# A change to a kernel

A Trainium2 kernel in raw Bass. Each change is traced through the code before it is run; then its result is given, and at the end why.

## The inputs

The reference program's inputs, by name, type and shape:

~~~text
L0_attn_a_hidden_states: float32 [4, 1024, 128]
L0_attn_a_attention_mask: int32 [4, 256]
L0_attn_a_ln_attn_g: float32 [128]
L0_attn_a_ln_attn_b: float32 [128]
L0_attn_a_Wq: float32 [128, 128]
L0_attn_a_bq: float32 [128]
L0_attn_a_Wk: float32 [128, 128]
L0_attn_a_bk: float32 [128]
L0_attn_a_Wv: float32 [128, 128]
L0_attn_a_bv: float32 [128]
L0_attn_a_ln_conv_g: float32 [128]
L0_attn_a_ln_conv_b: float32 [128]
L0_attn_a_conv_w: float32 [128, 32, 4]
L0_attn_a_conv_b: float32 [128]
L0_attn_a_ln_boom_g: float32 [128]
L0_attn_a_ln_boom_b: float32 [128]
L0_attn_a_Wb: float32 [512, 128]
L0_attn_a_bb: float32 [512]
L0_attn_a_Wu: float32 [128, 512]
L0_attn_a_bu: float32 [128]
L0_attn_b_w_in: float32 [384, 128]
L0_attn_b_w_out: float32 [128, 128]
L0_ffn_Wg: float32 [8, 128, 512]
L0_ffn_Wu: float32 [8, 128, 512]
L0_ffn_Wd: float32 [8, 512, 128]
~~~

## The kernel

This version passes the check below. Parts that the changes do not touch are left out, as marked.

~~~python
from contextlib import ExitStack
import concourse.bass as bass
import numpy as np
from concourse import mybir
F32 = mybir.dt.float32
F32R = mybir.dt.float32r
BF16 = mybir.dt.bfloat16
I32 = mybir.dt.int32
BF16_NP = mybir.dt.np(BF16)
ALU = mybir.AluOpType
ACT = mybir.ActivationFunctionType
AX = mybir.AxisListType
P = 128
D = 128
B, S = 4, 1024
TOK = B * S
NT = 512
TILES = TOK // NT
SUB = NT // P
BLK = S // P
# ... lines 21 to 24 left out
CH = EXPERTS * FFN // P
WCOLS = EXPERTS * FFN
HEADS, HD = 16, 8
HG = 4
NG = HEADS // HG
UNITS = B * NG
PARTS = 3
PAIRS = [(0, 0), (0, 1), (0, 2), (1, 0), (1, 1), (2, 0)]
QK_ROWS = len(PAIRS) * HD
AL_ROWS = 12
K1 = QK_ROWS + AL_ROWS
K2 = K1 + PARTS
HALF = P // 2
# ... lines 38 to 43 stand in the diff
    return [(0, 1)] if 2 * w <= NT else [(0,), (1,)]
# ... lines 45 to 50 stand in the diff
        + [(0, i, 0, hps) for i in range(SUB) for hps in in_turns((i + 1) * P)])
JOB_WIDTH = [NT if c > kc else (i % SUB + 1) * P for c, i, kc, _ in JOBS]
JOBS_C1 = sum(1 for job in JOBS if job[0] == 1)
JOBS_KC1 = sum(1 for job in JOBS if job[2] == 1)
assert len(JOBS) == NG_S
PROJECT_STEPS, PROJECT_FROM = 9, 1
JOBS_BESIDE = [0, 4, 4, 4, 3, 3, 2, 0, 0]
RING = 3
STORED = 16 * 8
NEG = -1e30
AT = {"tok": (0, 1), "T1": (2, 4), "copy": (2, 4), "conv": (5, 6), "a1": (6, 7), "T5": (7, 8),
# ... lines 62 to 75 left out
T_Q, T_K, T_V, T_BOOM, T_DOWN, T_CONV, T_IN, T_OUT = 0, 1, 2, 3, 7, 11, 15, 18
T_COUNT = 19
def build(nc, ap):
    x_in, out = ap["hidden"], ap["out"]
    with ExitStack() as ctx:
        def sb(name, shape, dt=F32, stack=ctx):
            return stack.enter_context(nc.sbuf_tensor(name, shape, dt))
        def sem(name):
            return ctx.enter_context(nc.semaphore(name))
        x = sb("x", [P, (SUB + TOK // P) * P])
        w_hi = [sb(f"w_hi{m}", [P, WCOLS], F32R) for m in range(3)]
        w_lo = [sb(f"w_lo{m}", [P, WCOLS], F32R) for m in range(3)]
# ... lines 88 to 94 stand in the diff
        wout = sb("wout", [P, D])
        half = sb("half", [P, B * BLK])
        eps = sb("eps", [P, B * BLK])
        zeros = sb("zeros", [P, B * BLK])
        zcol = sb("zcol", [P, 1])
        fence = sb("fence", [P, 1])
        st = sb("st", [P, SUB, 6])
        mv = sb("mv", [P, SUB, 2])
        lnw = sb("lnw", [P, 2, SUB])
        ntok = sb("ntok", [P, NT])
        ps = ctx.enter_context(nc.psum_tensor("ps", [P, 8, NT], F32))
# ... lines 106 to 110 left out
        mpart = sb("mpart", [MROWS, PARTS, P], BF16)
# ... lines 112 to 118 left out
        with ExitStack() as one:
            q2, k2 = (sb(n, [P, 2, S], BF16, one) for n in ("qs2", "ks2"))
            v_tok = sb("v_tok", [P, BLK, D], F32, one)
            rl = sb("rl", [P, SUB, HG], F32, one)
# ... lines 123 to 127 left out
        with ExitStack() as two:
            wt = sb("wt", [P, T_IN * P], F32, two)
            rinv = sb("rinv", [P, S], F32, two)
            a0T = sb("a0T", [P, S], F32, two)
            hT = sb("hT", [P, TAPS - 1 + S], F32, two)
            h2T = sb("h2T", [P, S], F32, two)
            work = sb("work", [P, 4, S], F32, two)
            a0_tok, hc_tok, cq, pq = (work[:, i, :] for i in range(4))
            gel = work[:].rearrange("p i (a n) -> p (i a) n", n=NT)
            stx = sb("stx", [P, B * BLK, 6], F32, two)
            mvx = sb("mvx", [P, B * BLK, 2], F32, two)
            tmpx = sb("tmpx", [P, 4, B * BLK], F32, two)
            lnx = sb("lnx", [P, 4, B * BLK], F32, two)
            lns = sb("lns", [P, 4, BLK], F32, two)
            sta = sb("sta", [P, BLK, 6], F32, two)
            mva = sb("mva", [P, BLK, 2], F32, two)
            lna = sb("lna", [P, 4, BLK], F32, two)
            raw1 = [sb(f"raw1{m}", [P, S], F32, two) for m in range(3)]
        raw = (raw0, raw1)
        with ExitStack() as two:
            q0, k0 = (sb(n, [P, 2, S], BF16, two) for n in ("qs0", "ks0"))
            q1, k1 = (sb(n, [P, 2, S], BF16, two) for n in ("qs1", "ks1"))
            with ExitStack() as gg:
                qkp = sb("qkp", [P, RING, 2, PARTS, NT], BF16, gg)
                qkr = sb("qkr", [P, 2, 2, NT], F32, gg)
                v_out = sb("v_out", [P, RING, NT], F32, gg)
                ntok2 = sb("ntok2", [P, NT], F32, gg)
                xp_hi = sb("xp_hi", [P, NT], F32R, gg)
                xp_lo = sb("xp_lo", [P, NT], F32R, gg)
# ... lines 157 to 163 stand in the diff
        md = nc.dram_tensor("md", (4, PARTS, MROWS, P), BF16, kind="Internal").ap()
        names = """x_loaded x_rest_loaded small_loaded zeros pool_setup conv_loaded
            wraw_T wt_ready par_T par_ready rinv_ready
            raw_loaded0 raw_loaded1 split_hi split_lo
            a_stx a_mvx a_lnx a_lns a_pool a_tokd a_toka a_T a_copyD a_hT a_conv a_a1 a_T5 a_st5 a_mv5
            a_n5 a_T7 a_h2 a_q a_k a_v a_cumq a_meanq a_kq a_cumk a_meank a_vq a_a2 a_T9 a_st9 a_mv9
            a_n9 a_T10 a_h3 a_up a_hid0 a_hid1 a_gel a_dn a_y a_T13 a_x1 stored""".split()
        s = {n: sem(n) for n in names}
        FF_NAMES = "st mv rs norm xT xhi xlo gate up silu prod hhi hlo dn y_done y_out yT xadd".split()
        FS = [{n: sem(f"ff{layer}_{n}") for n in FF_NAMES} for layer in range(2)]
# ... lines 174 to 180 stand in the diff
        def bank(n):
            return ps[:, n, :]
        def xs(blk, n=1):
            return x[:, bass.ds(blk * P + NT, n * P)]
        def col(r):
            return par[:, r:r + 1]
        def W(slot, n=1):
            return wt[:, slot * P:(slot + n) * P]
        x_blk = x_in.rearrange("b s d -> (b s) d").rearrange("(n p) d -> p n d", p=P)
        o_blk = out.rearrange("b s d -> (b s) d").rearrange("(n p) d -> p n d", p=P)
        SMALL_ROWS = [("ln_conv_g", R_CONV_G), ("ln_conv_b", R_CONV_B), ("conv_b", R_CONV_BIAS),
# ... lines 192 to 211 left out
        def store_qkv(sp, t):
            done, tok = G[f"stored{t % RING}"], slice(t * NT, (t + 1) * NT)
            sp.wait_ge(G["third"], t * 2 + 2)
            sp.wait_ge(G["second"], t * 2 + 2)
            sp.wait_ge(G["first"], t * 2 + 2)
            for m, (i, rows) in [(0, (0, slice(0, 3))), (0, (1, slice(3, 5))), (0, (2, slice(5, 6))),
                                 (1, (0, slice(0, 4, 3))), (1, (0, slice(5, 6))), (1, (1, slice(1, 5, 3))),
                                 (1, (2, slice(2, 3)))]:
                copies = len(range(len(PAIRS))[rows])
                sp.dma_start(qkd[m].rearrange("r f t -> f r t")[:, rows, tok],
                             qkp[:, t % RING, m, i, :].unsqueeze(1).to_broadcast([P, copies, NT])).then_inc(done, 16)
            sp.wait_ge(G["vcopy"], t + 1)
            sp.dma_start(vd.rearrange("(n p) d -> p n d", p=P)[:, t * SUB:(t + 1) * SUB, :],
                         v_out[:, t % RING, :].rearrange("p (n d) -> p n d", d=D)).then_inc(done, 16)
# ... lines 226 to 231 stand in the diff
                for c in (1, 0):
                    tok, at = slice(b * S + c * NT, b * S + (c + 1) * NT), slice(c * NT, (c + 1) * NT)
                    got = T[f"loaded{slot}{c}"]
                    for e in range(2):
                        r, hs = e * HALF, slice(g * HG + 2 * e, g * HG + 2 * e + 2)
                        for m, dst in ((0, qs[slot]), (1, ks[slot])):
                            sp.dma_start(dst[r:r + QK_ROWS, :, at],
                                         qkd[m].rearrange("r (d h) t -> (r d) h t", h=HEADS)[:, hs, tok]).then_inc(got, 16)
                        sp.dma_start(qs[slot][r + QK_ROWS:r + K1, :, at], ap["al_q"][:, hs, at]).then_inc(got, 16)
                        sp.dma_start(ks[slot][r + QK_ROWS:r + K2, :, at], ap["al_k"][:, hs, at]).then_inc(got, 16)
            def load_v(b):
                sp.dma_start(v_tok[:], vd.rearrange("(n p) d -> p n d", p=P)[:, b * BLK:(b + 1) * BLK, :]
                             ).then_inc(T["v_loaded"], 16)
            sp.dma_start(later[:], ap["later"]).then_inc(T["later_loaded"], 16)
            for t in range(TILES):
                if t == TILES - 1:
                    sp.wait_ge(FS[0]["xadd"], TILES + 1)
                    load_v(0)
                    load_unit(2)
                store_qkv(sp, t)
                if t == 1:
                    sp.wait_ge(G["stored0"], STORED)
                    sp.wait_ge(G["stored1"], STORED)
                    load_unit(0)
# ... lines 256 to 268 stand in the diff
                if m < 2:
                    to, src = to.rearrange("p (d h) -> p h d", h=HEADS), src.rearrange("p (h d) -> p h d", h=HEADS)
                yield to, src
        def ring(n, k, job):
            at = (2 * (n * NG_S + k) + job) % 3
            return ps[:, 2 * at:2 * at + 2, :]
        def beside(k):
            return ps[:, 2 * (k % 2):2 * (k % 2) + 2, :]
        def heads(buf, hps, w):
            return buf[:, :, 0:len(hps) * w].rearrange("p e (a w) -> p e a w", w=w)
        def part(t, m, i):
            return qkp[:, t % RING, m, i, :]
        @block.sync
        def _(sp):
            for b in range(B):
                sp.dma_start(x[:, (SUB + b * BLK) * P:(SUB + b * BLK + BLK) * P].rearrange("p (n d) -> p n d", d=D),
                             x_blk[:, b * BLK:(b + 1) * BLK, :]).then_inc(s["x_loaded" if b == 0 else "x_rest_loaded"], 16)
            load_matrices(sp)
            for r in range(4):
                if r >= 2:
                    sp.wait_ge(s["split_lo"], (r - 1) * 3)
                for m in range(3):
                    n = 2 if m < 2 else BLK
                    sp.dma_start(raw[r % 2][m][:, :].rearrange("p (n f) -> p n f", n=n),
                                 ffn_src[m][:, r * n:(r + 1) * n, :]).then_inc(s[f"raw_loaded{r % 2}"], 16)
            attention_loads(sp)
            with sp.Fori(0, TILES) as t:
                sp.wait_ge(FS[1]["xadd"], t + 2)
                sp.dma_start(o_blk[:, bass.ds(t * SUB, SUB), :],
                             xs(t * SUB, SUB).rearrange("p (n d) -> p n d", d=D)).then_inc(s["stored"], 16)
            sp.wait_ge(s["stored"], 16 * TILES)
        @block.gpsimd
        def _(pool):
# ... lines 302 to 308 left out
            setup(g.affine_select(out=ident[:], in_=ident[:], compare_op=ALU.not_equal, fill=1.0, base=0,
                                  pattern=[[-1, P]], channel_multiplier=1))
            setup(g.memset(half[:], -0.5))
            setup(g.memset(eps[:], EPS))
            setup(g.memset(zeros[:], 0.0))
# ... lines 314 to 321 left out
            def late_setup():
                setup(g.iota(rinv[:].bitcast(I32), pattern=[[1, S]], base=1, channel_multiplier=0))
            def norms_of_input(lo, hi):
                pool.wait_ge(s["a_mvx"], hi)
                done = [10 if lo else 0]
                def link(ins):
                    done[0] += 1
                    ins.then_inc(s["a_lnx"], 1)
                    pool.wait_ge(s["a_lnx"], done[0])
                e, h, z = eps[:, lo:hi], half[:, lo:hi], zeros[:, lo:hi]
# ... lines 332 to 344 left out
            def inner_norm(base, got, n_got, u):
                sl, one = slice(u * SUB, (u + 1) * SUB), slice(0, SUB)
                pool.wait_ge(got, n_got)
                done = [0]
                def link(ins):
                    done[0] += 1
                    ins.then_inc(s["a_pool"], 1)
                    pool.wait_ge(s["a_pool"], base + done[0])
                link(g.tensor_tensor(lna[:, 0, sl], mva[:, sl, 1], eps[:, one], ALU.add))
                link(g.tensor_tensor(lna[:, 1, sl], lna[:, 0, sl], half[:, one], ALU.pow))
                link(g.tensor_tensor(lna[:, 2, sl], mva[:, sl, 0], lna[:, 1, sl], ALU.mult))
                link(g.tensor_tensor(lna[:, 3, sl], zeros[:, one], lna[:, 2, sl], ALU.subtract))
# ... lines 357 to 374 left out
            for p in range(2 * CH):
# ... lines 376 to 378 left out
                if p in SPLIT_AT[:3]:
                    r = SPLIT_AT.index(p)
# ... lines 381 to 386 left out
            def rstd4(f, n0, mv=mv, lnw=lnw):
                g.tensor_tensor(lnw[:, 0, :], mv[:, :, 1], eps[:, 0:SUB], ALU.add).then_inc(f["rs"], 1)
                pool.wait_ge(f["rs"], n0 + 1)
                g.tensor_tensor(lnw[:, 1, :], lnw[:, 0, :], half[:, 0:SUB], ALU.pow).then_inc(f["rs"], 1)
            def project_step(t, r):
# ... lines 392 to 394 left out
                if r == 8:
                    for m in range(2):
                        pool.wait_ge(G["second"], t * 2 + m + 1)
                        g.tensor_tensor(part(t, m, 2), qkr[:, t % 2, m, :], part(t, m, 1),
# ... lines 399 to 414 left out
                    if p == NORM_AT[0]:
                        norm(TILES - 1)
                    if p >= PROJECT_FROM:
                        project_step(*divmod(p - PROJECT_FROM, PROJECT_STEPS))
            ffn_beside_sequences(FS[0])
            def attention():
                for r in range(PROJECT_STEPS):
                    project_step(TILES - 1, r)
                wait_stored(pool)
                g.memset(vp[:], 0.0).then_inc(T["init"], 1)
# ... lines 425 to 431 stand in the diff
            def transpose4(dst, src):
                for j in range(SUB):
                    mm = pe.transpose(dst[:, j * P:(j + 1) * P], src[:, j * P:(j + 1) * P], ident[:])
                return mm
            def sequence_step(b, p, first=False):
                for u in range(2):
                    dst, sl = bank(5 + u), slice(u * NT, (u + 1) * NT)
                    if p == AT["T1"][u]:
                        pe.wait_ge(s["a_tokd"], b * BLK + SUB * (u + 1))
                        pe.wait_ge(s["a_toka"], b * BLK + SUB * (u + 1))
# ... lines 442 to 448 left out
                    if p == AT["conv"][u]:
# ... lines 450 to 452 left out
                        for k in range(TAPS):
                            mm = pe.matmul(dst, W(T_CONV + k), hT[:, u * NT + k:u * NT + k + NT],
                                           start=(k == 0), stop=(k == TAPS - 1))
                        mm.then_inc(s["a_conv"], 1)
                    if p == AT["T5"][u]:
                        pe.wait_ge(s["a_a1"], b * 2 + u + 1)
                        transpose4(dst, a0T[:, sl]).then_inc(s["a_T5"], 1)
                    if p == AT["T7"][u]:
                        pe.wait_ge(s["a_n5"], b * BLK + SUB * (u + 1))
                        transpose4(dst, a0_tok[:, sl]).then_inc(s["a_T7"], 1)
                    if p == AT["q"][u]:
# ... lines 464 to 466 left out
                        pe.matmul(dst, W(T_Q), h2T[:, sl], start=True, stop=True).then_inc(s["a_q"], 1)
# ... lines 468 to 473 left out
                    if p == AT["v"][u]:
                        pe.wait_ge(s["a_cumq"], b * 2 + u + 1)
                        pe.matmul(dst, W(T_V), h2T[:, sl], start=True, stop=True).then_inc(s["a_v"], 1)
                    if p == AT["T9"][u]:
# ... lines 478 to 480 left out
                        transpose4(dst, a0T[:, sl]).then_inc(s["a_T9"], 1)
                    if p == AT["T10"][u]:
                        pe.wait_ge(s["a_n9"], b * BLK + SUB * (u + 1))
                        transpose4(dst, a0_tok[:, sl]).then_inc(s["a_T10"], 1)
# ... lines 485 to 495 left out
                    for c in range(4):
                        if p == DOWN_AT[u * 4 + c]:
# ... lines 498 to 500 left out
                            mm = pe.matmul(dst, W(T_DOWN + c), gel[:, u * 4 + c, :], start=(c == 0), stop=(c == 3))
                            if c == 3:
                                mm.then_inc(s["a_dn"], 1)
                    if p == AT["T13"][u]:
                        pe.wait_ge(s["a_y"], b * 2 + u + 1)
                        transpose4(dst, a0T[:, sl]).then_inc(s["a_T13"], 1)
# ... lines 507 to 511 left out
            for t in range(T_COUNT):
# ... lines 513 to 517 left out
                mm = pe.transpose(bank(t // 4)[:, (t % 4) * P:(t % 4 + 1) * P], src, ident[:])
            mm.then_inc(s["wraw_T"], 1)
# ... lines 520 to 524 left out
            def project_step(t, r):
# ... lines 526 to 530 left out
                if r == 5:
                    pe.wait_ge(G["xlo"], t + 1)
                    for m in range(2):
                        w, dst = slice(m * D, (m + 1) * D), bank(5 + m)
                        if m and t:
                            pe.wait_ge(G["rest"], t * 2)
                        pe.matmul(dst, win_hi[:, w], xp_hi[:], start=True, stop=False)
                        pe.matmul(dst, win_hi[:, w], xp_lo[:], start=False, stop=False)
                        pe.matmul(dst, win_lo[:, w], xp_hi[:], start=False, stop=True).then_inc(G["qk"], 1)
                if r == 7:
                    w = slice(2 * D, 3 * D)
                    pe.wait_ge(G["rest"], t * 2 + 1)
                    for j in range(SUB):
# ... lines 544 to 546 left out
                        mm = pe.matmul(bank(5)[:, tok], xp_hi[:, tok], win_lo[:, w], start=False, stop=True)
                    mm.then_inc(G["v"], 1)
            def ffn(f, sequences):
                def gate_up(h, c):
                    w = slice(c * P, (c + 1) * P)
                    for m, sig in ((0, "gate"), (1, "up")):
                        dst = bank(2 * m + c % 2)
                        pe.matmul(dst, w_hi[m][:, w], xn_hi[:, h, :], start=True, stop=False)
                        pe.matmul(dst, w_hi[m][:, w], xn_lo[:, h, :], start=False, stop=False)
                        pe.matmul(dst, w_lo[m][:, w], xn_hi[:, h, :], start=False, stop=True).then_inc(f[sig], 1)
                def down(h, c):
                    w = slice(c * P, (c + 1) * P)
                    dst = bank(4)
                    pe.matmul(dst, w_hi[2][:, w], h_hi[:, c % 2, :], start=(c == 0), stop=False)
                    pe.matmul(dst, w_hi[2][:, w], h_lo[:, c % 2, :], start=False, stop=False)
                    mm = pe.matmul(dst, w_lo[2][:, w], h_hi[:, c % 2, :], start=False, stop=(c == CH - 1))
                    mm.then_inc(f["y_done"] if c == CH - 1 else f["dn"], 1)
# ... lines 564 to 590 left out
                if sequences:
                    pe.wait_ge(f["norm"], SUB)
                    transpose4(bank(7), ntok).then_inc(f["xT"], 1)
                pe.wait_ge(f["xlo"], 1)
                gate_up(0, 0)
                gate_up(0, 1)
                with pe.Fori(0, TILES // 2 - 1) as i:
                    pair(i, False)
                pair(TILES // 2 - 1, True)
                pe.wait_ge(f["y_out"], TILES + 1)
                transpose4(bank(7), yS).then_inc(f["yT"], 1)
# ... lines 602 to 613 stand in the diff
                    w, diag = JOB_WIDTH[k], c == kc
                    for a, hp in enumerate(hps):
                        dst = [buf[:, e, a * w:(a + 1) * w] for e in range(2)]
                        for e in range(2):
                            r = slice(e * HALF, e * HALF + K1)
# ... lines 619 to 651 stand in the diff
                def result_T(n, c):
                    pe.wait_ge(T["o_out"], n * 2 + 2 - c)
                    transpose4(bank(7), ntok).then_inc(T["oT"], 1)
                def context_T(b, u):
                    pe.wait_ge(T["ctx"], b * (2 * NG) + 2 * NG)
                    if u == 1:
                        pe.wait_ge(T["xadd"], b * 2 + 1)
                    transpose4(bank(7), ctxt[:, u * SUB:(u + 1) * SUB, :].rearrange("p j d -> p (j d)")
                               ).then_inc(T["cT"], 1)
                def project_out(b, u):
                    pe.wait_ge(T["c_out"], b * 2 + u + 1)
                    for j in range(SUB):
                        mm = pe.matmul(bank(7)[:, j * P:(j + 1) * P], ctxT[:, j * P:(j + 1) * P],
                                       wout[:], start=True, stop=True)
                    mm.then_inc(T["proj"], 1)
                def unit(n):
                    b, g = divmod(n, NG)
                    more = n < UNITS - 1
                    for k, (st, hps) in enumerate(TURNS):
                        for c in range(2):
                            if k == FIRST_OF_C[c]:
# ... lines 673 to 678 stand in the diff
                                pe.wait_ge(T[f"loaded{nxt}{1 if k == 0 else 0}"], ((n + 1) // SLOTS + 1) * LOADS)
# ... lines 680 to 691 stand in the diff
                            else:
# ... lines 693 to 706 stand in the diff
                            elif g == 0:
                                pe.wait_ge(T["xadd"], b * 2)
                            else:
# ... lines 710 to 716 stand in the diff
                                pe.wait_ge(T["ctx"], n * 2)
                            result_T(n, 1)
                    if not more:
                        pe.wait_ge(T["ctx"], n * 2 + 1)
                        pe.wait_ge(FS[1]["norm"], SUB)
                        transpose4(bank(7), ntok).then_inc(FS[1]["xT"], 1)
                pe.wait_ge(T["later_loaded"], 16)
                k = 0
                for r in range(PROJECT_STEPS):
                    project_step(TILES - 1, r)
                    for _ in range(JOBS_BESIDE[r]):
                        if k in (0, JOBS_KC1):
                            pe.wait_ge(T[f"loaded0{1 if k == 0 else 0}"], LOADS)
                        if k >= 2:
                            pe.wait_ge(T["reduced"], k - 1)
                        take_max(k, 0, beside(k))
                        k += 1
                    if r == 5:
                        pe.wait_ge(FS[0]["xadd"], TILES + 1)
                        pe.wait_ge(T["combined"], 1)
                        maxima_T(1)
                pe.wait_ge(G["vcopy"], TILES)
                pe.wait_ge(G["rest"], TILES * 2)
# ... lines 740 to 746 stand in the diff
                    context_T(B - 1, u)
                    project_out(B - 1, u)
                pe.wait_ge(T["xadd"], B * 2)
            pe.wait_ge(s["split_lo"], 12)
            ffn(FS[0], True)
            attention()
            ffn(FS[1], False)
        @block.scalar
        def _(act):
            a = nc.scalar
            load_rows(act)
            def small_matrices():
# ... lines 759 to 762 left out
                for dst, src in w_in_blocks(win_hi):
                    a.copy(dst, src).then_inc(s["wt_ready"], 1)
                a.copy(wout[:], bank(4)[:, 2 * P:3 * P]).then_inc(s["wt_ready"], 1)
                act.wait_ge(s["par_ready"], 1)
            def sequence_step(b, p, first=False):
                for u in range(2):
# ... lines 769 to 782 left out
                    for name, got, done in (("norm5", "a_pool", "a_n5"), ("norm9", "a_pool", "a_n9")):
                        if p == AT[name][u]:
                            act.wait_ge(s[got], b * 16 + 4 * u + (4 if name == "norm5" else 12))
                            for j in blocks:
                                a.activation(a0_tok[:, j * P:(j + 1) * P], src[:, (j % SUB) * P:(j % SUB + 1) * P],
                                             ACT.Identity, bias=lna[:, 3, j:j + 1],
                                             scale=lna[:, 1, j:j + 1]).then_inc(s[done], 1)
                    for name, got, done, bias, scale in (("h2", "a_T7", "a_h2", R_ATTN_B, R_ATTN_G),
                                                         ("h3", "a_T10", "a_h3", R_BOOM_B, R_BOOM_G)):
                        if p == AT[name][u]:
                            act.wait_ge(s[got], b * 2 + u + 1)
                            a.activation(h2T[:, sl], src, ACT.Identity, bias=col(bias),
                                         scale=col(scale)).then_inc(s[done], 1)
                    if u == 0 and p in UP_AT[0:4]:
                        n = UP_AT.index(p)
# ... lines 798 to 804 left out
            for p in range(2 * CH):
# ... lines 806 to 808 left out
                if p in SPLIT_AT:
                    r = SPLIT_AT.index(p)
# ... lines 811 to 813 left out
            def project_step(t, r):
# ... lines 815 to 817 left out
                if r == 5:
                    if t >= RING:
                        act.wait_ge(G[f"stored{t % RING}"], STORED * (t // RING))
                    for m in range(2):
                        act.wait_ge(G["qk"], t * 2 + m + 1)
                        a.activation(part(t, m, 0), bank(5 + m), ACT.Copy,
# ... lines 824 to 827 left out
                if r == 8:
                    for m in range(2):
                        act.wait_ge(G["rest"], t * 2 + m + 1)
                        a.copy(part(t, m, 1), qkr[:, t % 2, m, :]).then_inc(G["second"], 1)
# ... lines 832 to 869 left out
            def attention():
                def place_values(b, g):
                    act.wait_ge(T["v_loaded"], b * 16 + 16)
                    a.copy(vp[:, g % 2, :, :, 0:HD],
                           v_tok[:, :, g * HG * HD:(g + 1) * HG * HD].rearrange("p j (h d) -> p j h d", h=HG)
                           ).then_inc(T["vp"], 1)
                def result_out(n, c):
                    at = n * 2 + 1 - c
                    act.wait_ge(T["pv"], at + 1)
                    if at:
                        act.wait_ge(T["oT"], at)
                    a.copy(ntok[:], bank(6)).then_inc(T["o_out"], 1)
                def context_out(b, u):
                    act.wait_ge(T["cT"], b * 2 + u + 1)
# ... lines 884 to 935 stand in the diff
                for u in range(2):
                    context_out(B - 1, u)
            ffn(FS[0], True)
            attention()
            ffn(FS[1], False)
        @block.vector
        def _(dve):
            v = nc.vector
            v.memset(zcol[:], 0.0).then_inc(s["zeros"], 1)
            dve.wait_ge(s["zeros"], 1)
            def parameters():
# ... lines 947 to 949 left out
                for (dst, src), (hi, _) in zip(w_in_blocks(win_lo), w_in_blocks(win_hi)):
                    v.tensor_tensor(dst, src, hi.bitcast(F32), ALU.subtract).then_inc(s["wt_ready"], 1)
# ... lines 952 to 956 left out
            def norm_steps(f, st=st, mv=mv, lnw=lnw, ntok=ntok):
                def stats4(t, n0):
                    for j in range(SUB):
                        v.bn_stats(st[:, j, :], xs(t * SUB + j)).then_inc(f["st"], 1)
                    dve.wait_ge(f["st"], n0 + SUB)
                    v.memset(fence[:], 0.0)
                    for j in range(SUB):
                        v.bn_aggr(mv[:, j, :], st[:, j, :]).then_inc(f["mv"], 1)
# ... lines 965 to 1079 left out
            def project_step(t, r):
# ... lines 1081 to 1090 left out
                if r in (6, 7):
# ... lines 1092 to 1095 left out
                    v.scalar_tensor_tensor(qkr[:, t % 2, m, :], bank(5 + m), SCALE if m == 0 else 1.0,
                                           part(t, m, 0), ALU.mult, ALU.subtract).then_inc(G["rest"], 1)
# ... lines 1098 to 1152 left out
            def attention():
                def reduce_job(k, buf, base):
                    c, i, kc, hps = JOBS[k]
                    to = (negp[:, kc, :] if c == 1 else negm[:, 0, :]).rearrange("p (e a n) -> p e a n", e=2, a=2)
                    dve.wait_ge(T["job"], base + (k + 1))
                    v.tensor_reduce(to[:, :, hps[0]:hps[-1] + 1, i % SUB], heads(buf, hps, JOB_WIDTH[k]),
                                    AX.X, ALU.max, negate=True).then_inc(T["reduced"], 1)
                    if k == JOBS_C1 - 1:
                        dve.wait_ge(T["reduced"], base + JOBS_C1)
                        v.tensor_tensor(negm[:, 1, :], negp[:, 0, :], negp[:, 1, :], ALU.min).then_inc(T["combined"], 1)
                def split_max(e):
                    src = bank(7)[0:MROWS, 0:P]
                    if e:
                        dve.wait_ge(T["m_stored"], e * 16)
                    dve.wait_ge(T["mT"], e + 1)
                    v.tensor_copy(mpart[:, 0, :], src).then_inc(T["m_parts"], 1)
                    dve.wait_ge(T["m_parts"], e * 3 + 1)
                    v.tensor_tensor(mres[:], src, mpart[:, 0, :], ALU.subtract).then_inc(T["m_split"], 1)
                    dve.wait_ge(T["m_split"], e + 1)
                    v.tensor_copy(mpart[:, 1, :], mres[:]).then_inc(T["m_parts"], 1)
                    dve.wait_ge(T["m_parts"], e * 3 + 2)
                    v.tensor_tensor(mpart[:, 2, :], mres[:], mpart[:, 1, :],
                                    ALU.subtract).then_inc(T["m_parts"], 1)
                def normalise(n, g, c):
                    src = bank(7).rearrange("p (t h w) -> p t h w", t=SUB, h=HG)
                    at = n * 2 + 1 - c
                    dve.wait_ge(T["oT"], at + 1)
                    v.reciprocal(rl[:], src[:, :, :, HD]).then_inc(T["onorm"], 1)
                    dve.wait_ge(T["onorm"], at + 1)
                    v.tensor_tensor(
                        ctxt[:, c * SUB:(c + 1) * SUB, g * HG * HD:(g + 1) * HG * HD].rearrange(
                            "p t (h d) -> p t h d", h=HG),
                        src[:, :, :, 0:HD], rl[:].unsqueeze(3).to_broadcast([P, SUB, HG, HD]),
                        ALU.mult).then_inc(T["ctx"], 1)
                def add_projection(b, u):
                    dve.wait_ge(T["proj"], b * 2 + u + 1)
                    v.tensor_tensor(xs(b * BLK + u * SUB, SUB), xs(b * BLK + u * SUB, SUB), bank(7),
                                    ALU.add).then_inc(T["xadd"], 1)
                def unit(n):
                    b, g = divmod(n, NG)
                    more = n < UNITS - 1
                    for k in range(NG_S):
                        if more:
# ... lines 1196 to 1210 stand in the diff
                k = 0
                for r in range(PROJECT_STEPS):
                    project_step(TILES - 1, r)
                    for _ in range(JOBS_BESIDE[r]):
                        reduce_job(k, beside(k), 0)
                        k += 1
                    if r == 5:
                        split_max(0)
                for n in range(UNITS):
                    unit(n)
                first_norm(FS[1], 5)
                normalise(UNITS - 1, NG - 1, 0)
                for u in range(2):
                    add_projection(B - 1, u)
# ... lines 1225 to 1237 left out
def bf16_parts(a, n):
    parts, rest = [], np.asarray(a, np.float64)
    for _ in range(n):
        p = rest.astype(BF16_NP)
        parts.append(p)
        rest = rest - p.astype(np.float64)
    return parts
def alibi_rows():
    slope = (2.0 ** (-8.0 / HEADS * (np.arange(HEADS, dtype=np.float32) + 1.0))).astype(np.float32)
    pos = np.arange(S)
    cut = [(pos // P * P).astype(BF16_NP), (pos % P).astype(BF16_NP)]
    k_rows = np.ones((AL_ROWS + PARTS, HEADS, S), BF16_NP)
    q_rows = np.zeros((AL_ROWS, HEADS, S), BF16_NP)
    r = 0
    for c in cut:
        for p in bf16_parts(slope, PARTS):
            k_rows[r], q_rows[r] = c[None, :], p[:, None]
            k_rows[r + 1], q_rows[r + 1] = -p[:, None], c[None, :]
# ... lines 1256 to 1269 stand in the diff
    from concourse.bass_utils import run_bass_kernel_spmd
    nc = bacc.Bacc("TRN2", target_bir_lowering=False, num_devices=1)
    arrays, aps = {}, {}
    for short, name in NAMES.items():
        arrays[f"in_{short}"] = np.ascontiguousarray(inputs["L0_" + name])
    arrays["in_al_k"], arrays["in_al_q"] = alibi_rows()
    arrays["in_later"] = later_steps()
    for name, a in arrays.items():
        aps[name[3:]] = nc.dram_tensor(name, a.shape, mybir.dt.from_np(a.dtype), kind="ExternalInput").ap()
    aps["out"] = nc.dram_tensor("out_0", (B, S, D), F32, kind="ExternalOutput").ap()
# ... lines 1280 to 1282 left out
~~~

## The check

Each version is built for the chip and then run in the instruction-level simulator with its race detector on. The run must end, and the outputs must be finite and agree with the reference within bounds. A version can fail by a data race, a semaphore race, a deadlock, NaN or inf, wrong values, a read of memory that it has not written, or a refusal by the build. The simulator fills memory that was never written with NaN and refuses most reads of bytes that still belong to an earlier tile. The race detector takes semaphore waits and drains, with what follows from them, as order. Queue order serves between TensorE's matmuls and transposes, except in the row-tile case below; on another engine it does not order a compute instruction's write after an earlier compute instruction's read, whatever the distance. It also counts as data races, when nothing orders them, two engines on one PSUM bank and 32-partition quadrant, reads included; two matmuls from different row tiles of one tiling mode into one bank and quadrant; and two Pool instructions in which different Q7 cores both read or both write the same 16 partitions, the cores being counted from each operand's start partition. A wait on an engine's compute instruction covers its earlier compute instructions. Most reads of SBUF or PSUM bytes last written under another tensor's name are refused, padding included.

## Change 1, to the kernel above

~~~diff
--- before.py
+++ after.py
@@ -38,6 +38,7 @@
 MROWS = HG * SUB
 SCALE = float(np.float32(1.0) / np.sqrt(np.float32(HD)))
 SLOTS = 3
+PR = 3
 STEPS = [(c, j) for c in (1, 0) for j in range(SUB * c + SUB)]
 WIDTH = [(c + 1) * NT - max(c * NT, j * P) for c, j in STEPS]
 def in_turns(w):
@@ -45,6 +46,7 @@
 TURNS = [(st, hps) for st in range(len(STEPS)) for hps in in_turns(WIDTH[st])]
 NG_S = len(TURNS)
 TURNS_TO = [sum(1 for st, _ in TURNS if st <= last) for last in range(len(STEPS))]
+MASKED = [st for st, (c, j) in enumerate(STEPS) if j >= c * SUB]
 FIRST_OF_C = {1: 0, 0: TURNS_TO[2 * SUB - 1]}
 JOBS = ([(1, i, 1, hps) for i in range(SUB, 2 * SUB) for hps in in_turns((i - SUB + 1) * P)]
         + [(1, i, 0, hps) for i in range(SUB, 2 * SUB) for hps in in_turns(NT)]
@@ -88,7 +90,7 @@
         xn_hi = sb("xn_hi", [P, 2, NT], F32R)
         xn_lo = sb("xn_lo", [P, 2, NT], F32R)
         ident = sb("ident", [P, P])
-        later = sb("later", [P, 2, 2, P + HALF], BF16)
+        later = sb("later", [P, 3, P + HALF], BF16)
         par = sb("par", [P, PAR_ROWS])
         win_hi = sb("win_hi", [P, 3 * D], F32R)
         win_lo = sb("win_lo", [P, 3 * D], F32R)
@@ -157,7 +159,7 @@
             vp = sb("vp", [P, 2, BLK, HG, 32], F32, two)
             ctxt = sb("ctxt", [P, BLK, D], F32, two)
             ctxT = sb("ctxT", [P, NT], F32, two)
-            pr = sb("pr", [P, 2, HG, NT], F32, two)
+            pr = sb("pr", [P, PR, HG, NT], F32, two)
             qs, ks = (q0, q1, q2), (k0, k1, k2)
         qkd = [nc.dram_tensor(n, (len(PAIRS), D, TOK), BF16, kind="Internal").ap() for n in ("qd", "kd")]
         vd = nc.dram_tensor("vd", (TOK, D), F32, kind="Internal").ap()
@@ -174,7 +176,7 @@
         PREP_NAMES = "st mv rs norm xT xhi xlo qk v first rest second third vcopy stored0 stored1 stored2".split()
         G = {n: sem(f"prep_{n}") for n in PREP_NAMES}
         ATT_NAMES = """init v_loaded loaded00 loaded01 loaded10 loaded11 loaded20 loaded21 m_loaded0 m_loaded1 vp
-            later_loaded scores exp pv o_out oT onorm ctx job reduced combined mT m_split
+            later_loaded scores exp masked pv o_out oT onorm ctx job reduced combined mT m_split
             m_parts m_stored cT c_out proj xadd""".split()
         T = {n: sem(f"att_{n}") for n in ATT_NAMES}
         block = ctx.enter_context(nc.Block())
@@ -226,6 +228,16 @@
         def wait_stored(engine):
             for slot in range(RING):
                 engine.wait_ge(G[f"stored{slot}"], STORED * len(range(slot, TILES, RING)))
+        def maxima_out(q, e):
+            q.wait_ge(T["m_parts"], e * 3 + 3)
+            q.dma_start(md[e % 4].rearrange("i r q -> r i q"), mpart[:]).then_inc(T["m_stored"], 16)
+        def maxima_in(q, e, n, c):
+            q.wait_ge(T["m_stored"], e * 16 + 16)
+            rows = md[e % 4].rearrange("i (e a n) q -> e i a (n q)", e=2, a=2)
+            for half in range(2):
+                r = half * HALF
+                q.dma_start(qs[n % SLOTS][r + K1:r + K2, :, c * NT:(c + 1) * NT], rows[half]
+                            ).then_inc(T[f"m_loaded{c}"], 16)
         def attention_loads(sp):
             def load_unit(n):
                 b, g, slot = n // NG, n % NG, n % SLOTS
@@ -256,13 +268,18 @@
                 if t == 2:
                     load_unit(1)
             wait_stored(sp)
-            for n in range(1, UNITS):
-                if n + 2 < UNITS:
+            for n in range(UNITS):
+                if n and n + 2 < UNITS:
                     sp.wait_ge(T["scores"], n * NG_S)
                     load_unit(n + 2)
                 if n % NG == NG - 2 and n // NG + 1 < B:
                     sp.wait_ge(T["vp"], n + 2)
                     load_v(n // NG + 1)
+                maxima_out(sp, n * 2 + 1)
+                maxima_in(sp, n * 2 + 1, n, 0)
+                if n + 1 < UNITS:
+                    maxima_out(sp, n * 2 + 2)
+                    maxima_in(sp, n * 2 + 2, n + 1, 1)
         def w_in_blocks(dst):
             for m, src in enumerate((bank(3)[:, 3 * P:4 * P], bank(4)[:, 0:P], bank(4)[:, P:2 * P])):
                 to = dst[:, m * D:(m + 1) * D]
@@ -425,7 +442,15 @@
                 pool.wait_ge(T["init"], 1)
                 g.memset(vp[:, :, :, :, HD:HD + 1], 1.0).then_inc(T["init"], 1)
                 pool.wait_ge(T["init"], 2)
+            def mask_step(n, st):
+                pool.wait_ge(T["exp"], n * NG_S + TURNS_TO[st])
+                seen = pr[:, st % PR, :, HALF:P]
+                g.affine_select(out=seen, in_=seen, compare_op=ALU.is_ge, fill=0.0, base=HALF,
+                                pattern=[[0, HG], [1, HALF]], channel_multiplier=-1).then_inc(T["masked"], 1)
             attention()
+            for n in range(UNITS):
+                for st in MASKED:
+                    mask_step(n, st)
             ffn(FS[1])
         @block.tensor
         def _(pe):
@@ -602,12 +627,12 @@
                 if not sequences:
                     pe.wait_ge(f["xadd"], TILES + 1)
             def attention():
-                def hide_later(dst, job):
-                    for hf in range(2):
+                def hide_later(dst, tables):
+                    for at, n in enumerate(tables):
                         for e in range(2):
                             r = slice(e * HALF, (e + 1) * HALF)
-                            mm = pe.matmul(dst[e][:, hf * HALF:(hf + 1) * HALF], later[r, job, hf, 0:P],
-                                           later[r, job, hf, P:P + HALF], start=False, stop=hf == 1)
+                            mm = pe.matmul(dst[e][:, at * HALF:(at + 1) * HALF], later[r, n, 0:P],
+                                           later[r, n, P:P + HALF], start=False, stop=n == tables[-1])
                     return mm
                 def take_max(k, slot, buf):
                     c, i, kc, hps = JOBS[k]
@@ -619,33 +644,35 @@
                             mm = pe.matmul(dst[e], qs[slot][r, hp, i * P:(i + 1) * P],
                                            ks[slot][r, hp, kc * NT:kc * NT + w], start=True, stop=not diag)
                         if diag:
-                            mm = hide_later([d[:, w - P:w] for d in dst], 1)
+                            mm = hide_later([d[:, w - P:w] for d in dst], (0, 1))
                     mm.then_inc(T["job"], 1)
                 def maxima_T(c):
                     pe.transpose(bank(7)[0:MROWS, 0:P], negm[:, c, :], ident[:]).then_inc(T["mT"], 1)
                 def scores(n, k):
                     st, hps = TURNS[k]
                     c, j = STEPS[st]
-                    slot, w, q0, diag = n % SLOTS, WIDTH[st], max(c * NT, j * P), j >= c * SUB
+                    slot, w, q0 = n % SLOTS, WIDTH[st], max(c * NT, j * P)
                     buf = ring(n, k, 0)
                     for a, hp in enumerate(hps):
                         dst = [buf[:, e, a * w:(a + 1) * w] for e in range(2)]
                         for e in range(2):
                             r = slice(e * HALF, e * HALF + K2)
                             mm = pe.matmul(dst[e], ks[slot][r, hp, j * P:(j + 1) * P], qs[slot][r, hp, q0:q0 + w],
-                                           start=True, stop=not diag)
-                        if diag:
-                            mm = hide_later([d[:, 0:P] for d in dst], 0)
+                                           start=True, stop=st not in MASKED)
+                        if st in MASKED:
+                            mm = hide_later([d[:, 0:HALF] for d in dst], (2,))
                     mm.then_inc(T["scores"], 1)
                 def weigh(n, st):
                     c, j = STEPS[st]
                     q0 = max(c * NT, j * P) - c * NT
                     pe.wait_ge(T["exp"], n * NG_S + TURNS_TO[st])
+                    if st in MASKED:
+                        pe.wait_ge(T["masked"], n * len(MASKED) + MASKED.index(st) + 1)
                     if j == 0 and n * 2 + 1 - c > 0:
                         pe.wait_ge(T["o_out"], n * 2 + 1 - c)
                     for h in range(HG):
                         mm = pe.matmul(ps[32 * h:32 * h + 32, 6, q0:NT], vp[:, n % 2, j, h, :],
-                                       pr[:, st % 2, h, 0:NT - q0], start=(j == 0),
+                                       pr[:, st % PR, h, 0:NT - q0], start=(j == 0),
                                        stop=(j == SUB * c + SUB - 1))
                     if j == SUB * c + SUB - 1:
                         mm.then_inc(T["pv"], 1)
@@ -673,6 +700,11 @@
                                 pe.wait_ge(T[f"m_loaded{c}"], n * 32 + 32)
                         pe.wait_ge(T["reduced"], (n + 1) * NG_S + (k - 1 if n or k else 0) if more else (n + 1) * NG_S)
                         scores(n, k)
+                        if k == 0:
+                            pe.wait_ge(T["vp"], n + 1)
+                        for m, done in ((n, k), (n - 1, k + NG_S)):
+                            if m >= 0 and done - 1 in TURNS_TO:
+                                weigh(m, TURNS_TO.index(done - 1))
                         if more:
                             nxt = (n + 1) % SLOTS
                             if k in (0, JOBS_KC1):
@@ -680,12 +712,6 @@
                             if n * NG_S + k:
                                 pe.wait_ge(T["exp"], n * NG_S + k)
                             take_max(k, nxt, ring(n, k, 1))
-                        if k == 0 and n:
-                            weigh(n - 1, len(STEPS) - 1)
-                        if k and TURNS[k - 1][0] != st:
-                            if k == TURNS_TO[0]:
-                                pe.wait_ge(T["vp"], n + 1)
-                            weigh(n, TURNS[k - 1][0])
                         if k == 2:
                             if n:
                                 pe.wait_ge(T["ctx"], n * 2 - 1)
@@ -693,14 +719,14 @@
                                 pe.wait_ge(T["m_split"], 1)
                             pe.wait_ge(T["reduced"], (n + 1) * NG_S)
                             maxima_T(0)
-                        if k == 4 and n:
+                        if k == 5 and n:
                             pe.wait_ge(T["m_split"], n * 2 + 2)
                             result_T(n - 1, 0)
                         if g == 0 and n:
-                            if k in (6, 10):
-                                context_T(b - 1, (k - 6) // 4)
-                            if k in (8, 12):
-                                project_out(b - 1, (k - 8) // 4)
+                            if k in (7, 10):
+                                context_T(b - 1, (k - 7) // 3)
+                            if k in (9, 12):
+                                project_out(b - 1, (k - 9) // 3)
                         if k == 14 and more:
                             if n == 0:
                                 pe.wait_ge(T["m_split"], 2)
@@ -710,7 +736,7 @@
                                 pe.wait_ge(T["ctx"], n * 2)
                             pe.wait_ge(T["combined"], n + 2)
                             maxima_T(1)
-                        if k == 17:
+                        if k == 18:
                             if more:
                                 pe.wait_ge(T["m_split"], n * 2 + 3)
                             else:
@@ -740,7 +766,8 @@
                 wait_stored(pe)
                 for n in range(UNITS):
                     unit(n)
-                weigh(UNITS - 1, len(STEPS) - 1)
+                for st in (len(STEPS) - 2, len(STEPS) - 1):
+                    weigh(UNITS - 1, st)
                 pe.wait_ge(FS[1]["xlo"], 1)
                 result_T(UNITS - 1, 0)
                 for u in range(2):
@@ -884,52 +911,34 @@
                     if u == 1:
                         act.wait_ge(T["proj"], b * 2 + 1)
                     a.copy(ctxT[:], bank(7)).then_inc(T["c_out"], 1)
-                def maxima_out(e):
-                    act.wait_ge(T["m_parts"], e * 3 + 3)
-                    act.dma_start(md[e % 4].rearrange("i r q -> r i q"), mpart[:]).then_inc(T["m_stored"], 16)
-                def maxima_in(e, n, c):
-                    act.wait_ge(T["m_stored"], e * 16 + 16)
-                    rows = md[e % 4].rearrange("i (e a n) q -> e i a (n q)", e=2, a=2)
-                    for half in range(2):
-                        r = half * HALF
-                        act.dma_start(qs[n % SLOTS][r + K1:r + K2, :, c * NT:(c + 1) * NT], rows[half]
-                                      ).then_inc(T[f"m_loaded{c}"], 16)
                 def unit(n):
                     b, g = divmod(n, NG)
                     more = n < UNITS - 1
                     for k, (st, hps) in enumerate(TURNS):
                         w = WIDTH[st]
                         act.wait_ge(T["scores"], n * NG_S + k + 1)
-                        a.activation(pr[:, st % 2, :, :].rearrange("p (e a) q -> p e a q", e=2)[
+                        a.activation(pr[:, st % PR, :, :].rearrange("p (e a) q -> p e a q", e=2)[
                                          :, :, hps[0]:hps[-1] + 1, 0:w],
                                      heads(ring(n, k, 0), hps, w), ACT.Exp).then_inc(T["exp"], 1)
                         if k == 0 and n == 0:
                             act.wait_ge(T["init"], 2)
                             place_values(0, 0)
-                        if k == 1 and n:
+                        if k == 2 and n:
                             result_out(n - 1, 0)
                         if k == 3 and more:
                             place_values((n + 1) // NG, (n + 1) % NG)
-                        if k == 5:
-                            maxima_out(n * 2 + 1)
-                        if k == 8:
-                            maxima_in(n * 2 + 1, n, 0)
-                        if g == 0 and n and k in (7, 11):
-                            context_out(b - 1, (k - 7) // 4)
-                        if k == 15:
+                        if g == 0 and n and k in (8, 11):
+                            context_out(b - 1, (k - 8) // 3)
+                        if k == 16:
                             result_out(n, 1)
-                        if k == 16 and more:
-                            maxima_out(n * 2 + 2)
-                        if k == NG_S - 1 and more:
-                            maxima_in(n * 2 + 2, n + 1, 1)
                         if k == NG_S - 1 and not more:
                             act.wait_ge(FS[1]["xT"], 1)
                             a.copy(xn_hi[:, 0, :], bank(7)).then_inc(FS[1]["xhi"], 1)
                 for r in range(PROJECT_STEPS):
                     project_step(TILES - 1, r)
                     if r == 7:
-                        maxima_out(0)
-                maxima_in(0, 0, 1)
+                        maxima_out(act, 0)
+                maxima_in(act, 0, 0, 1)
                 for n in range(UNITS):
                     unit(n)
                 result_out(UNITS - 1, 0)
@@ -1196,15 +1205,15 @@
                             reduce_job(k, ring(n, k, 1), (n + 1) * NG_S)
                         if k == 3:
                             split_max(n * 2 + 1)
-                        if k == 5 and n:
+                        if k == 6 and n:
                             normalise(n - 1, (g - 1) % NG, 0)
-                        if g == 0 and n and k in (9, 14):
-                            add_projection(b - 1, (k - 9) // 5)
+                        if g == 0 and n and k in (10, 13):
+                            add_projection(b - 1, (k - 10) // 3)
                         if k == 15 and more:
                             split_max(n * 2 + 2)
                         if k == 15 and not more:
                             first_norm(FS[1], 0)
-                        if k == 18:
+                        if k == 19:
                             normalise(n, g, 1)
                             if not more:
                                 first_norm(FS[1], 3)
@@ -1256,14 +1265,13 @@
             r += 2
     return k_rows, q_rows
 def later_steps():
-    out = np.zeros((P, 2, 2, P + HALF), BF16_NP)
+    out = np.zeros((P, 3, P + HALF), BF16_NP)
     p, line = np.arange(P)[:, None] % HALF, np.arange(P)[None, :]
     for hf in range(2):
         part = line[:, hf * HALF:(hf + 1) * HALF]
-        r = p + hf * HALF + 1
-        out[:, 0, hf, 0:P], out[:, 0, hf, P:] = line >= r, NEG * (part < r)
         r = p + hf * HALF
-        out[:, 1, hf, 0:P], out[:, 1, hf, P:] = line < r, NEG * (part >= r)
+        out[:, hf, 0:P], out[:, hf, P:] = line < r, NEG * (part >= r)
+    out[:, 2, 0:P], out[:, 2, P:] = line >= p + 1, NEG * (line[:, 0:HALF] < p + 1)
     return out
 def kernel(**inputs):
     import concourse.bacc as bacc
~~~

### Trace

1. Hunks in order.
- `PR = 3`: `pr` gets three slots. `MASKED` lists the diagonal steps.
- `later` becomes [P,3,192]. `pr` becomes [P,3,4,512]. New semaphore `masked`.
- `maxima_out`/`maxima_in` take a queue. SP issues them for e >= 1, and the SP loop starts at n = 0.
- Pool: `mask_step`, an `affine_select` on `pr[:, st % PR, :, HALF:P]`.
- PE: `hide_later` takes tables. `scores` hides only 64 columns. `weigh` waits on `masked` and runs one turn later. Bank 7 users shift in k.
- ACT and DVE: matching shifts in k. `later_steps`: three tables.

2. Constants. c=1 widths are 512 for j=0..4, then 384, 256, 128; c=0 widths are 512, 384, 256, 128. `TURNS_TO` = [2,4,6,8,10,12,13,14,16,18,19,20], NG_S = 20, `MASKED` = [4..11]. Jobs: 6 with c=1,kc=1 and 8 with c=1,kc=0, so JOBS_C1 = 14. `FIRST_OF_C[0]` = 14.

3. Space. The `gg` group is 18432 + 8192 + 6144 + 2048 + 4096 = 38912 bytes. The group after it is vp 8192 + ctxt 4096 + ctxT 2048 + pr 24576 = 38912. The peak does not move, and `later` shrinks by 384 bytes. Slot 2 of `pr` now overlays the end of `v_out`, `ntok2` and `xp_*`. Its first write is exp(0,4), after scores on a PE queue that has passed its last `project_step` and `wait_stored(pe)`. Closed.

4. Are the mask values right? Table 2 sums over r in 0..63 the product (key >= r+1) * NEG * (q < r+1). For q < 64 and key > q, r = q contributes; for key <= q nothing does. Columns 64..127 keep 64 + i - p >= 0, which is key <= query. Future keys there pass through Exp unmasked. ALiBi adds at most 63 * 0.707, about 45, above the permitted maximum, so overflow near 88 would need a large q·k gap. `fill=0.0` then replaces the value. Pool touches SBUF only, and all operands start at partition 0.

5. `pr` reuse. weigh(st) runs at turn TURNS_TO[st]+1. The next exp into that slot starts at turn TURNS_TO[st+2], at least TURNS_TO[st]+2. st 5: weigh at 13, next writer at 14. st 10: weigh at k=0 of the next unit, writer st 1 at k=2. ACT waits on `scores`, which covers the earlier weigh, and weigh has waited on `masked`. All three accesses are ordered.

6. `vp`. place_values(n+1) at ACT k=3 overwrites the slot weigh(n-1,11) reads at PE k=1. ACT has waited for scores(n,3), issued after that weigh. Ordered.

7. Maxima on SP. split_max(1) waits `m_stored` >= 16 before raising `m_parts`, so SP's e=1 increment follows ACT's e=0 increment. ACT is past its own wait, since scores(0,0) needs `m_loaded1`. At n=2 SP waits `vp` >= 4, met at ACT k=3 of that unit, well before PE needs `m_loaded0` at k=14. No cycle.

8. Bank 7 at n=4:
- k=2 maxima_T(0), DVE k=3; k=5 result_T after `m_split`, DVE k=6.
- k=7 context_T after `ctx` 8, ACT k=8; k=9 project_out, DVE k=10.
- k=10 context_T waits `xadd` 1. DVE reaches it because take_max(10) comes earlier in PE's k=10. Then ACT k=11, PE k=12, DVE k=13.
- k=14 maxima_T(1) waits `xadd` 2; k=18 result_T after `m_split`.
Each handover has a wait.

9. Could the end deadlock? Pool enters `ffn(FS[1])` only after mask_step(15,11), which needs `exp` 320. PE's wait on `FS[1]["norm"]` stands under `if not more:` outside the k loop, so scores(15,19) is already issued. ACT's `xT` wait follows exp(15,19). No cycle.

10. Scores and job banks when `more` holds. `ring` uses `(2 * (n * NG_S + k) + job) % 3`. scores K reuses the pair of job K-2, which the `reduced` wait covers. Job K reuses the pair of scores K-1, which `pe.wait_ge(T["exp"], n * NG_S + k)` covers. Closed for n = 0..14.

11. And at n = 15, with no jobs? The `exp` wait beside take_max stands under `if more:` and disappears. scores(15,k) then reuses the pair of scores(15,k-3), so PE needs `exp` >= 300 + k - 2 first. For k=0, 2*300 % 3 = 0: banks 0 and 1. For k=3, 606 % 3 = 0: banks 0 and 1 again. `exp` >= 301 is required before scores(15,3).
PE waits in unit 15 before scores(15,3):
- k=0: `m_loaded1`, `reduced` 320, `vp` 16, then weigh(14,10): `exp` 299 and `masked` 119.
- k=1: `reduced` 320, then weigh(14,11): `exp` 300 and `masked` 120.
- k=2: no weigh, since 1 is not in `TURNS_TO`; `ctx` 29 and `reduced` 320, both DVE work of unit 14.
- k=3: `reduced` 320, then scores.
None follows exp(15,0). `scores` holds no wait itself, and weigh(15,0), with its `exp` 302, comes after `scores(n, k)` in the same turn.

12. Did the removed lines supply it? The old `if k and TURNS[k - 1][0] != st` ran weigh(15,0) at k=2, waiting `exp` 302 before scores(15,3). Delaying weigh by one turn removed that protection.

13. More places. scores(15,5) needs 303: weigh(15,0) at k=3 waits `o_out` 30, which ACT raises after exp(15,2), so it is covered. scores(15,7) needs 305, but the latest wait is 304 at k=5; exp(15,4) remains open. The fault repeats in that unit.

14. Finding. In the last unit, matmuls write banks 0 and 1, all quadrants, while ACT's exp of turn 0 may still read them. The Trainium skill's PSUM page says TensorE and ScalarE on one bank and quadrant collide, and that the hardware does not arbitrate. The missing order is fixed in the program. Masking, space, bank 7 and SP order close. The forecast is a data race at scores(15,3) against exp(15,0).

Verdict before the run: it fails with a data race (chance of passing: 5 in 100).

### Result

The version failed with a data race.

~~~text
PsumBankConflict: PSUM bank conflict (core 0): PE WRITE(ps) and the earlier Activation READ(ps) both use PSUM bank 0, partitions 0-31, and nothing orders them: the earlier instruction is Activation instruction #1109 and engine PE is only synchronized with Activation instructions through #1108.
Prior Instruction I-12566 : ACT Activation wait:S[att_scores]>=301 out=[dt.float32@pr_set:[[6144, 128], [1024, 2], [1, 512]]] in=[dt.float32@ps_set:[[4096, 128], [1, 1024]], 0, 1, 0] func=ActivationFunctionType.Exp  update:S[att_exp]++1
Current Instruction I-8724 :  PE Matmult wait:S[att_reduced]>=320 out=[dt.float32@ps_set:[[4096, 128], [1, 512]]] in=[dt.bfloat16@qs0_set+1536:[[2048, 63], [1, 512]], dt.bfloat16@ks0_set+1152:[[2048, 63], [1, 128]]] start_tensor_calc=True stop_tensor_calc=True tile_size=(64, 128) tile_position=(0, 0) 
~~~

## Trying a fix

Steps 11 to 14 found this fault. `att_scores` >= 301 marks exp(15,0), Activation #1109; PE is ordered only through #1108. The Matmult (`qs0_set+1536`, `ks0_set+1152`) is scores(15,3), bank 0. One `exp` wait before each last-unit `scores` also covers step 13's later turns.

~~~diff
--- before.py
+++ after.py
@@ -700,4 +700,6 @@
                                 pe.wait_ge(T[f"m_loaded{c}"], n * 32 + 32)
                         pe.wait_ge(T["reduced"], (n + 1) * NG_S + (k - 1 if n or k else 0) if more else (n + 1) * NG_S)
+                        if k > 2 and not more:
+                            pe.wait_ge(T["exp"], n * NG_S + k - 2)
                         scores(n, k)
                         if k == 0:
~~~

The count 300 + k - 2 includes exp(15,k-3), the last reader of the pair that scores(15,k) writes, so every reuse from k = 3 is ordered. That exp needs only scores already issued; `result_out` at k=2 and k=16 needs weigh(14,11) and weigh(15,7), issued at k=1 and k=15, so no cycle appears. No space is added. The remaining risk is a fault in the final steps or in the output values that this stop hid. Chance of passing: 89 in 100.

The patched version passed the check.

The pass confirms that the missing `exp` wait was the reported fault and that no cycle follows; the patched version was not run on a chip. The patch cures it by awaiting the earlier reader, and gives up only PE running further ahead of ACT in the last unit. The text above the patch says "before each last-unit `scores`", but the patch waits from k = 3 on; k = 0 to 2 are ordered by the `reduced` wait and by weigh(14,11).

## Why change 1 failed

The deciding rule, in the check and on the Trainium skill's PSUM page, is that two engines may not be on one bank and quadrant unordered. Before the change, `weigh(15,0)` ran at k=2, and its wait for 302 stood before `scores(15,3)`. The page reports errors and wrong data measured on trn2, so on a chip the results would be wrong or flagged with an error if the accesses overlapped.

The trace in hindsight. Step 11 decided it by listing each wait in unit 15 before `scores(15,3)` and finding no `exp` wait past 300; step 12 named the moved `weigh`. Both hold. Step 4 rests on a guess about the inputs, "would need a large q·k gap"; the patched version keeps that masking and passes, which settles it only for the simulator's inputs. The second site in step 13, `scores(15,7)` needing 305 with 304 awaited, was not reached by the failing run; the patched version waits for 305 there, so no run tested that site without the wait. The pass also fits the closings on `pr` reuse, bank 7 and the SP queue.

To carry over. When a consumer carrying a wait is moved later in a software pipeline, recompute for every iteration, above all the last one where a conditional block drops out, whether each reuse of a PSUM bank still follows a wait for its previous reader.
